# A change to a kernel

A Trainium2 kernel in raw Bass. Each change is traced through the code before it is run; then its result is given, and at the end why.

## The inputs

From the reference program:

~~~python
kernel_name = 'mk_xattn_ffn_d2_seqx_r4_8f4743'
~~~

The reference program's inputs, by name, type and shape:

~~~text
x: float32 [4, 1024, 256]
ctx_1024: float32 [4, 77, 256]
mask_BxSxS2_ik0: int32 [4, 1024, 77]
L0_xattn_Wq: float32 [256, 256]
L0_xattn_bq: float32 [256]
L0_xattn_Wk: float32 [256, 256]
L0_xattn_bk: float32 [256]
L0_xattn_Wv: float32 [256, 256]
L0_xattn_bv: float32 [256]
L0_xattn_Wo: float32 [256, 256]
L0_xattn_bo: float32 [256]
L0_ffn_W1: float32 [256, 1024]
L0_ffn_b1: float32 [1024]
L0_ffn_quantum_phases: float32 [1024]
L0_ffn_quantum_weights_real: float32 [1024]
L0_ffn_quantum_weights_imag: float32 [1024]
L0_ffn_W2: float32 [1024, 256]
L0_ffn_b2: float32 [256]
L1_xattn_W_kv: float32 [256, 512]
L1_xattn_b_kv: float32 [512]
L1_xattn_W_q: float32 [256, 256]
L1_xattn_b_q: float32 [256]
L1_xattn_W_o: float32 [256, 256]
L1_xattn_b_o: float32 [256]
L1_ffn_w_gate: float32 [704, 256]
L1_ffn_w_up: float32 [704, 256]
L1_ffn_w_down: float32 [256, 704]
~~~

## The kernel

This version passes the check below. Parts that the changes do not touch are left out, as marked.

~~~python
from contextlib import ExitStack
import concourse.bass as bass
from concourse import mybir
P = 128
ALU = mybir.AluOpType
ACT = mybir.ActivationFunctionType
AX = mybir.AxisListType
# ... lines 8 to 13 stand in the diff
KC = D // P
R = S // P
T = B * R
HK = H * KV
NCH = -(-HK // P)
HKP = NCH * P
CH = [c * P // KV for c in range(NCH)]
NJ = 3
VW = HD + 1
QB = 16
NF1 = -(-FF1 // P)
# ... lines 25 to 30 left out
GU_COLS = 2 * NF1 * D
W4_COLS = GU_COLS + KC * NF1 * P
W4_PIECES = 8
PIECE = W4_COLS // W4_PIECES
PB = PIECE // QB
C_BQ, C_BK, C_BV, C_B1, C_TH, C_WR, C_WI, C_END = 0, 4, 8, 12, 20, 28, 36, 44
def valid(t, n=T):
    return not isinstance(t, int) or 0 <= t < n
def wait(eng, sem, count):
    if not isinstance(count, int) or count > 0:
        eng.wait_ge(sem, count)
# ... lines 42 to 52 left out
def build(nc, x_in, ctx_in, mask_in, att0_in, att1_in, w1_in, w2_in, w4_in, cols_in, rows_in,
          blockmask_in, headmask_in, ident_in, out):
    with ExitStack() as ctx:
        def sb(name, shape, dt=F32):
            return ctx.enter_context(nc.sbuf_tensor(name, shape, dt))
        def sem(name):
            return ctx.enter_context(nc.semaphore(name))
        x = sb("x", [P, T, D])
        ident = sb("ident", [P, P])
        identb = sb("identb", [P, P], BF16)
        keyident = sb("keyident", [KV, 6 * KV], BF16)
        cols = sb("cols", [P, C_END])
        rows = sb("rows", [P, 3, D])
        blockmask = sb("blockmask", [P, NCH * NJ])
        headmask = sb("headmask", [P, 8])
        ctxc = sb("ctxc", [P, KC, B, 3 * KV])
        kT = sb("kT", [P, KC, B * KV])
        wat = [sb(f"wat{l}", [P, KC, 4 * D + HD]) for l in range(2)]
        kblk = sb("kblk", [P, B, KC, 8 * KV])
        vblk = sb("vblk", [P, B, NCH * NJ * VW])
# ... lines 73 to 86 stand in the diff
        in_x0, in_x, in_w1, in_mask, in_ffn, in_w4 = (
            sem(n) for n in ("in_x0", "in_x", "in_w1", "in_mask", "in_ffn", "in_w4"))
        w4_max, w4_scale, w4_inv, w4_scaled, w4_val, w4_exp, w4_pow, w4_sum, w4_round, w4_done = (
# ... lines 90 to 106 stand in the diff
            for k in range(KC):
                mm = nc.tensor.matmul(self.psK[h][:, 0:B * KV], wat[:, k, D + h * P:D + (h + 1) * P],
                                      ctxc[:, k, :, 0:KV], start=(k == 0), stop=(k == KC - 1))
            mm.then_inc(self.k_mm, 1)
        for k in range(KC):
            mm = nc.tensor.matmul(self.psB[:, 0:D],
                                  cols[:, C_BV + 2 * l + k:C_BV + 2 * l + k + 1].broadcast_to([P, P]),
                                  wat[:, k, 2 * D:3 * D], start=(k == 0), stop=(k == KC - 1))
        mm.then_inc(self.bias_mm, 1)
        for b in range(B):
            if b >= 2:
                pe.wait_ge(self.vblk_done, b - 1)
            for c in range(NCH):
                off, v0 = (c * P) % KV, 3 * D + CH[c] * HD
                for k in range(KC):
                    mm = nc.tensor.matmul(self.psV[b % 2][:, c * NJ * HD:(c + 1) * NJ * HD],
                                          ctxc[:, k, b, off:off + P], wat[:, k, v0:v0 + NJ * HD],
                                          start=(k == 0), stop=(k == KC - 1))
            mm.then_inc(self.v_mm, 1)
    def on_scalar(self, act):
        for h in range(KC):
            act.wait_ge(self.k_mm, h + 1)
            self.nc.scalar.activation(self.g["kT"][:, h, :], self.psK[h][:, 0:B * KV], ACT.Identity,
                                      bias=self.g["cols"][:, C_BK + 2 * self.l + h:C_BK + 2 * self.l + h + 1]
# ... lines 131 to 133 left out
        ve.tensor_tensor(self.g["kblk"][:, b, h, :].rearrange("p (n k) -> p n k", n=8),
                         self.g["kT"][:, h, b * KV:(b + 1) * KV].unsqueeze(1).broadcast_to([P, 8, KV]),
                         self.g["headmask"][:, :].unsqueeze(2).broadcast_to([P, 8, KV]),
                         ALU.mult).then_inc(self.kblk_done, 1)
# ... lines 138 to 140 left out
    def on_vector(self, dve):
# ... lines 142 to 149 left out
        for b in range(B):
# ... lines 151 to 154 left out
            nc.vector.tensor_tensor(vb[:, :, 0:HD],
                                    self.psV[b % 2][:, 0:NCH * NJ * HD].rearrange("p (n w) -> p n w", w=HD),
                                    g["blockmask"][:, :].unsqueeze(2).broadcast_to([P, NCH * NJ, HD]),
                                    ALU.mult).then_inc(self.vblk_done, 1)
def first_blocks(nc, sem, g):
    x, ident, identb, keyident, cols, wat = (g[n] for n in ("x", "ident", "identb", "keyident", "cols", "wat"))
    expo, coef, thb = g["expo"], g["coef"], g["thb"]
    with ExitStack() as ctx:
        def ps(name, shape, dt=F32):
            return ctx.enter_context(nc.psum_tensor(name, shape, dt))
        ang = ctx.enter_context(nc.sbuf_tensor("ang", [P, 4, 16], F32))
        blocks = ContextBlocks(nc, sem, g, 0, [ps(f"psK{h}", [P, 512]) for h in range(KC)],
                               [ps(f"psV{n}", [P, 512]) for n in range(2)], ps("psB", [P, 512]))
        in_const, in_ctx, in_w0, ang_link, ang_ready, sin_ready = (
            sem(n) for n in ("in_const", "in_ctx", "in_w0", "ang_link", "ang_ready", "sin_ready"))
        with nc.Block() as block:
            @block.sync
            def _(sp):
                ctx_in = g["ctx_in"].rearrange("(k p) (b n) -> k p b n", p=P, b=B)
                for rep in range(3):
                    for k in range(KC):
                        sp.dma_start(g["ctxc"][:, k, :, rep * KV:(rep + 1) * KV], ctx_in[k]).then_inc(in_ctx, 16)
                sp.dma_start(wat[0][:], g["att0_in"].rearrange("(k p) n -> p k n", p=P)).then_inc(in_w0, 16)
                xv = g["x_in"].rearrange("b (p r) d -> b p r d", r=R)
                sp.dma_start(x[:, 0:R, :], xv[0]).then_inc(g["in_x0"], 16)
# ... lines 180 to 187 stand in the diff
                                 g["mask_in"][b].rearrange("(p r) k -> p (r k)", r=R)).then_inc(g["in_mask"], 16)
                sp.dma_start(wat[1][:], g["att1_in"].rearrange("(k p) n -> p k n", p=P)).then_inc(g["in_w1"], 16)
            @block.tensor
            def _(pe):
                pe.wait_ge(in_ctx, 16 * 6)
                pe.wait_ge(in_const, 16 * 5)
                pe.wait_ge(in_w0, 16)
                blocks.on_tensor(pe)
            @block.scalar
            def _(act):
                for dst, src in ((cols, "cols_in"), (g["headmask"], "headmask_in"), (g["rows"], "rows_in"),
                                 (g["blockmask"], "blockmask_in"), (ident, "ident_in")):
                    act.dma_start(dst[:], g[src]).then_inc(in_const, 16)
# ... lines 201 to 205 left out
            def _(pool):
                nc.gpsimd.memset(expo[:, 0:1], -0.5)
                nc.gpsimd.memset(expo[:, 1:2], 1e-5)
                pool.wait_ge(in_const, 16 * 5)
                nc.gpsimd.tensor_copy(identb[:], ident[:])
# ... lines 211 to 214 left out
            def _(dve):
# ... lines 216 to 235 left out
                link(nc.vector.tensor_tensor(cs, ang[:, 3, 8:16], cols[:, C_WR:C_WR + 8], ALU.mult))
                link(nc.vector.tensor_tensor(sn, ang[:, 3, 0:8], cols[:, C_WI:C_WI + 8], ALU.mult))
                link(nc.vector.tensor_tensor(sn, sn, cs, ALU.add))
                link(nc.vector.scalar_tensor_tensor(coef[:], sn, 0.1, cols[:, C_WI:C_WI + 8], ALU.mult, ALU.mult))
                blocks.on_vector(dve)
def w4_scales(nc, dve, g, n):
    piece = g["w4"][:, n * PIECE:(n + 1) * PIECE].rearrange("p (b q) -> p b q", q=QB)
    sc, inv, neg = (g["w4scale"][:, j, n, :] for j in range(3))
    nc.vector.tensor_reduce(sc, piece, AX.X, ALU.max, apply_absolute_value=True).then_inc(g["w4_max"], 1)
    dve.wait_ge(g["w4_max"], n + 1)
    nc.vector.tensor_scalar(sc, sc, 1.0 / 6.0, 1e-12, ALU.mult, ALU.max).then_inc(g["w4_scale"], 1)
    dve.wait_ge(g["w4_scale"], n + 1)
    nc.vector.reciprocal(inv, sc).then_inc(g["w4_inv"], 1)
    nc.vector.tensor_scalar(neg, sc, -1.0, None, ALU.mult)
    dve.wait_ge(g["w4_inv"], n + 1)
    nc.vector.tensor_scalar(inv, inv, 1.0 - 2.0 ** -22, None, ALU.mult).then_inc(g["w4_scaled"], 1)
def w4_scale_up(nc, pool, g, n):
    piece = g["w4"][:, n * PIECE:(n + 1) * PIECE].rearrange("p (b q) -> p b q", q=QB)
    pool.wait_ge(g["w4_scaled"], n + 1)
# ... lines 255 to 270 stand in the diff
    nc.gpsimd.tensor_tensor(piece, w, piece, ALU.subtract).then_inc(g["w4_round"], 1)
    pool.wait_ge(g["w4_round"], n + 1)
    piece = piece.rearrange("p (b q) -> p b q", q=QB)
# ... lines 274 to 287 stand in the diff
        for m in range(2):
            for k in range(KC):
# ... lines 290 to 299 stand in the diff
                pe.wait_ge(g["in_w1"], 16)
                blocks.on_tensor(pe)
                for b in range(B):
                    if b >= 2:
                        pe.wait_ge(mb_done, b - 1)
                    for r in range(R):
                        t = b * R + r
                        mm = nc.tensor.transpose(psM[b % 2][:, r * P:(r + 1) * P], mb[:, t * KV:(t + 1) * KV],
                                                 identb[:])
                    mm.then_inc(mb_mm, 1)
                pe.wait_ge(blocks.kT_ready, KC)
                pe.wait_ge(blocks.bias_done, 1)
# ... lines 312 to 317 stand in the diff
            @block.scalar
            def _(act):
                blocks.on_scalar(act)
                for b in range(B):
                    act.wait_ge(mb_mm, b + 1)
# ... lines 323 to 335 stand in the diff
    wat, kblk, vblk = g["wat"][l], g["kblk"], g["vblk"]
    scale = float(HD) ** -0.5
    ROW = 2 * l
    with ExitStack() as ctx:
        def sb(name, shape, dt=F32):
            return ctx.enter_context(nc.sbuf_tensor(f"a{l}_{name}", shape, dt))
        def ps(name, shape, dt=F32):
            return ctx.enter_context(nc.psum_tensor(f"a{l}_{name}", shape, dt))
        def sm(name):
            return sem(f"a{l}_{name}")
        st = sb("st", [P, 2, 6])
        mv = sb("mv", [P, 2, 2])
        rstd = sb("rstd", [P, 2, 1])
        xhat = sb("xhat", [P, 2, D])
        xTs = sb("xTs", [P, 2, KC * P])
# ... lines 351 to 355 left out
        on = sb("on", [P, 2, D])
# ... lines 357 to 361 left out
        psY = ps("psY", [P, 512])
        pad_set, st_set, mv_ready, ve_set, rstd_ready, xhat_ready, bias_added = (sm(n) for n in (
            "pad_set", "st_set", "mv_ready", "ve_set", "rstd_ready", "xhat_ready", "bias_added"))
        xT_mm, xT_copied, q_mm, q_copied, score_mm, mx_set, shifted_ready, prob_mm, prob_ready = (sm(n) for n in (
            "xT_mm", "xT_copied", "q_mm", "q_copied", "score_mm", "mx_set", "shifted_ready", "prob_mm", "prob_ready"))
        pv_mm, rden_set, on_ready, oT_mm, oT_copied, y_mm, x_done = (sm(n) for n in (
            "pv_mm", "rden_set", "on_ready", "oT_mm", "oT_copied", "y_mm", "x_done"))
        FIRST, LAST, LOOP_FROM, LOOP_TO = -3, T + 2, 5, T - 3
# ... lines 370 to 558 left out
def ffn_sine(nc, sem, g):
    x, ident, cols, rows, expo = (g[n] for n in ("x", "ident", "cols", "rows", "expo"))
    w1, w2, coef, thb = g["w1"], g["w2"], g["coef"], g["thb"]
    G = 4
    NG = T // G
    NF = FF0 // P
    N = G * P
    AHEAD = 3
    with ExitStack() as ctx:
        def sb(name, shape, dt=F32):
            return ctx.enter_context(nc.sbuf_tensor(f"s_{name}", shape, dt))
        def ps(name, shape, dt=F32):
            return ctx.enter_context(nc.psum_tensor(f"s_{name}", shape, dt))
        def sm(name):
            return sem(f"s_{name}")
        st = sb("st", [P, G, 6])
        mv = sb("mv", [P, G, 2])
        rstd = sb("rstd", [P, G, 1])
        xhat = sb("xhat", [P, G, D])
        xTs = sb("xTs", [P, 2, KC, N])
# ... lines 579 to 582 left out
        hid = sb("hid", [P, 4, N])
        psH = [ps(f"psH{n}", [P, N]) for n in range(4)]
        psY = [ps(f"psY{n}", [P, 2, D]) for n in range(2)]
        psX = [ps(f"psX{n}", [P, G, P]) for n in range(KC)]
        st_set, mv_ready, ve_set, rstd_ready, xhat_ready, bias_added, xT_mm, xT_copied = (sm(n) for n in (
            "st_set", "mv_ready", "ve_set", "rstd_ready", "xhat_ready", "bias_added", "xT_mm", "xT_copied"))
        h_mm, arg_ready, turn_set, turns_set, red_set, red_ready, sine_ready, pre_ready, hid_ready = (
            sm(n) for n in ("h_mm", "arg_ready", "turn_set", "turns_set", "red_set", "red_ready", "sine_ready",
                            "pre_ready", "hid_ready"))
        hid_used, x_done = sm("hid_used"), sm("x_done")
        FIRST, LAST, LOOP_FROM, LOOP_TO = -1, NG + 1, 1, NG - 1
        def at(s, f):
            return s + f // NF, f % NF
        with nc.Block() as block:
            @block.vector
            def _(dve):
                def residual(s):
                    wait(dve, hid_used, NF * (s + 1))
                    wait(dve, bias_added, G * (s + 1))
                    for b in range(2):
                        xs = x[:, bass.ds(s * G + 2 * b, 2), :]
                        nc.vector.tensor_tensor(xs, xs, psY[b][:], ALU.add).then_inc(x_done, 1)
                def normalise(s, q):
                    t = s * G + q
                    wait(dve, rstd_ready, t + 1)
                    wait(dve, xT_mm, s)
                    nc.vector.tensor_scalar(xhat[:, q, :], x[:, t, :], mv[:, q, 0:1], rstd[:, q, :],
                                            ALU.subtract, ALU.mult).then_inc(xhat_ready, 1)
                def step(s, u):
# ... lines 612 to 623 stand in the diff
                            wait(dve, sine_ready, n + 1)
                            wait(dve, hid_ready, n - 1)
                            nc.vector.scalar_tensor_tensor(pre[:, f1 % 2, :], sine[:, f1 % 2, :],
                                                           coef[:, f1:f1 + 1], psH[f1 % 4][:], ALU.mult, ALU.add
                                                           ).then_inc(pre_ready, 1)
                        if f < 2 and valid(s + 1, NG):
                            for q in (2 * f, 2 * f + 1):
                                nc.vector.bn_stats(st[:, q, :], x[:, (s + 1) * G + q, :]).then_inc(st_set, 1)
                            wait(dve, st_set, (s + 1) * G + 2 * f + 2)
                        s2, f2 = at(s, f + AHEAD)
                        if valid(s2, NG):
# ... lines 635 to 637 left out
                            nc.vector.tensor_scalar(k, a, 1.0 / TWO_PI, MAGIC, ALU.mult, ALU.add
                                                    ).then_inc(turn_set, 1)
                            wait(dve, turn_set, n + 1)
                            nc.vector.tensor_scalar(k, k, MAGIC, -TWO_PI, ALU.subtract, ALU.mult
                                                    ).then_inc(turns_set, 1)
                            wait(dve, turns_set, n + 1)
                            nc.vector.tensor_tensor(a, a, k, ALU.add).then_inc(red_set, 1)
                            wait(dve, red_set, n + 1)
                            nc.vector.tensor_scalar(a, a, PI_IN, -PI_IN, ALU.min, ALU.max).then_inc(red_ready, 1)
                        if valid(s + 1, NG):
                            if f < 2:
                                for q in (2 * f, 2 * f + 1):
                                    nc.vector.bn_aggr(mv[:, q, :], st[:, q, :]).then_inc(mv_ready, 1)
# ... lines 651 to 653 left out
                run_steps(dve, step, FIRST, LAST, LOOP_FROM, LOOP_TO)
            @block.gpsimd
            def _(pool):
                def step(s, u):
                    if valid(s + 1, NG):
                        for q in range(G):
                            t = (s + 1) * G + q
                            wait(pool, mv_ready, t + 1)
                            nc.gpsimd.tensor_tensor(rstd[:, q, :], mv[:, q, 1:2], expo[:, 1:2], ALU.add).then_inc(ve_set, 1)
                            wait(pool, ve_set, t + 1)
                            nc.gpsimd.tensor_tensor(rstd[:, q, :], rstd[:, q, :], expo[:, 0:1], ALU.pow
                                                    ).then_inc(rstd_ready, 1)
                        for q in range(G):
                            t = (s + 1) * G + q
# ... lines 668 to 681 stand in the diff
                def step(s, u):
                    for f in range(NF):
                        if valid(s, NG):
                            n = NF * s + f
                            wait(act, pre_ready, n + 1)
                            wait(act, hid_used, n - 3)
                            nc.scalar.activation(hid[:, f % 4, :], pre[:, f % 2, :], ACT.Relu,
                                                 bias=cols[:, C_B1 + f:C_B1 + f + 1]).then_inc(hid_ready, 1)
                        s1, f1 = at(s, f + 1)
                        if valid(s1, NG):
# ... lines 692 to 696 left out
                        if f == 4 and valid(s + 1, NG):
                            wait(act, xT_mm, s + 2)
                            for k in range(KC):
                                last = nc.scalar.copy(xTs[:, 1 - u, k, :], psX[k][:].rearrange("p q n -> p (q n)"))
                            last.then_inc(xT_copied, 1)
                        s2, f2 = at(s, f + AHEAD)
                        if valid(s2, NG):
# ... lines 704 to 710 left out
            def _(pe):
                pe.wait_ge(g["in_ffn"], 32)
                def step(s, u):
                    for f in range(NF):
                        s2, f2 = at(s, f + AHEAD)
                        if valid(s2, NG):
                            n = NF * s2 + f2
                            if f2 == 0:
                                wait(pe, xT_copied, s2 + 1)
                            wait(pe, pre_ready, n - 3)
                            for k in range(KC):
                                mm = nc.tensor.matmul(psH[f2 % 4][:], w1[:, k, f2 * P:(f2 + 1) * P],
                                                      xTs[:, u if f + AHEAD < NF else 1 - u, k, :],
                                                      start=(k == 0), stop=(k == KC - 1))
                            mm.then_inc(h_mm, 1)
                        if valid(s, NG):
                            wait(pe, hid_ready, NF * s + f + 1)
                            for q in range(G):
                                if f == 0 and q % 2 == 0:
                                    wait(pe, x_done, 2 * (s - 1) + q // 2 + 1)
                                mm = nc.tensor.matmul(psY[q // 2][:, q % 2, :], hid[:, f % 4, q * P:(q + 1) * P],
                                                      w2[:, f, :], start=(f == 0 and q % 2 == 0),
                                                      stop=(f == NF - 1), skip_group_check=True)
                            mm.then_inc(hid_used, 1)
                        if f == 3 and valid(s + 1, NG):
                            wait(pe, xhat_ready, G * (s + 2))
                            for k in range(KC):
                                for q in range(G):
                                    mm = nc.tensor.transpose(psX[k][:, q, :], xhat[:, q, k * P:(k + 1) * P], ident[:])
# ... lines 740 to 746 stand in the diff
    with ExitStack() as ctx:
        def sb(name, shape, dt=F32):
            return ctx.enter_context(nc.sbuf_tensor(f"f_{name}", shape, dt))
        def ps(name, shape, dt=F32):
            return ctx.enter_context(nc.psum_tensor(f"f_{name}", shape, dt))
        def sm(name):
            return sem(f"f_{name}")
# ... lines 754 to 784 stand in the diff
            return ap.unsqueeze(2).broadcast_to([P, n, QB])
# ... lines 786 to 841 stand in the diff
                        wait(dve, quant["h"]["val_ready"], i - 1)
                        nc.vector.tensor_tensor(hid[:, u, :].rearrange("p (m n) -> p m n", m=2),
# ... lines 844 to 850 stand in the diff
            @block.gpsimd
            def _(pool):
                def scale_up(k, src, t, u):
                    q = quant[k]
                    wait(pool, q["scaled_ready"], t + 1)
                    nc.gpsimd.tensor_tensor(blocks(q["val"][:, u, :]), blocks(src), spread(q["inv"][:, u, :], q["n"]),
                                            ALU.mult).then_inc(q["val_ready"], 1)
                def scale_down(k, t, u, used, count):
                    q = quant[k]
                    wait(pool, q["round_ready"], t + 1)
                    wait(pool, used, count)
                    nc.gpsimd.tensor_tensor(blocks(q["res"][:, u, 0:q["n"] * QB]), blocks(q["val"][:, u, :]),
# ... lines 863 to 883 stand in the diff
                def step(i, u):
                    v = 1 - u
                    if valid(i):
                        wait(act, gu_mm, 2 * i + 1)
                        wait(act, hid_ready, i - 1)
                        nc.scalar.activation(silu[:, u, :].rearrange("p (m n) -> p m n", m=2), psG[:, :, 0:HALF],
                                             ACT.Silu).then_inc(silu_ready, 1)
                    if valid(i + 1):
# ... lines 892 to 898 stand in the diff
                            wait(act, hT_mm, 2 * t + n + 1)
                            if n == 0:
# ... lines 901 to 929 stand in the diff
                        mm.then_inc(xT_mm, 1)
                    if valid(i - 2):
                        t = i - 2
                        wait(pe, pad_set, 2)
                        wait(pe, quant["h"]["res_ready"], t + 1)
                        for n, (c0, c1) in enumerate(HT):
                            wait(pe, hT_copied, 2 * (t - 1) + n + 1)
                            for c in range(c0, c1):
                                mm = nc.tensor.transpose(psT[n][:, (c - c0) * P:(c - c0 + 1) * P],
                                                         quant["h"]["res"][:, u, c * P:(c + 1) * P], ident[:])
                            mm.then_inc(hT_mm, 1)
                        wait(pe, x_done, t)
                        for n, (c0, c1) in enumerate(HT):
                            wait(pe, hT_copied, 2 * t + n + 1)
                            for c in range(c0, c1):
                                mm = nc.tensor.matmul(psY[:, 0:D], hTs[:, u, c * P:(c + 1) * P], wdT[:, c, :],
                                                      start=(c == 0), stop=(c == NF1 - 1))
                        mm.then_inc(y_mm, 1)
                run_steps(pe, step, FIRST, LAST, LOOP_FROM, LOOP_TO)
            @block.sync
            def _(sp):
                for t in range(0, T, OUT_TILES):
# ... lines 952 to 1009 left out
~~~

## The check

Each version is built for the chip and then run in the instruction-level simulator with its race detector on. The run must end, and the outputs must be finite and agree with the reference within bounds. A version can fail by a data race, a semaphore race, a deadlock, NaN or inf, wrong values, a read of memory that it has not written, or a refusal by the build. The simulator fills memory that was never written with NaN and refuses most reads of bytes that still belong to an earlier tile.

## Change 1, to the kernel above

~~~diff
--- before.py
+++ after.py
@@ -8,6 +8,7 @@
 F32 = mybir.dt.float32
 BF16 = mybir.dt.bfloat16
 I32 = mybir.dt.int32
+F32R = mybir.dt.float32r
 B, S, D, KV = 4, 1024, 256, 77
 H, HD = 16, 16
 FF0, FF1 = 1024, 704
@@ -73,14 +74,8 @@
         mask = sb("mask", [P, T * KV], I32)
         mb = sb("mb", [P, T * KV], BF16)
         mbT = sb("mbT", [KV, T * P], BF16)
-        wff = sb("wff", [P, KC * 2 * FF1 + NF1 * D])
-        w1 = wff[:, 0:KC * FF0].rearrange("p (k n) -> p k n", k=KC)
-        w2 = wff[:, KC * FF0:KC * FF0 + FF0 // P * D].rearrange("p (k n) -> p k n", k=FF0 // P)
-        wguT = wff[:, 0:KC * 2 * FF1].rearrange("p (k n) -> p k n", k=KC)
-        wdT = wff[:, KC * 2 * FF1:].rearrange("p (c n) -> p c n", c=NF1)
         w4 = sb("w4", [P, W4_COLS])
         w4scale = sb("w4scale", [P, 3, W4_PIECES, PB])
-        w4pow = sb("w4pow", [P, 2, PIECE])
         expo = sb("expo", [P, 2])
         coef = sb("coef", [P, 8])
         thb = sb("thb", [P, 8])
@@ -90,17 +85,23 @@
             sem(n) for n in ("w4_max", "w4_scale", "w4_inv", "w4_scaled", "w4_val", "w4_exp", "w4_pow", "w4_sum",
                              "w4_round", "w4_done"))
         g = locals()
-        first_blocks(nc, sem, g)
-        attention(nc, sem, 0, g)
-        ffn_sine(nc, sem, g)
+        with ExitStack() as early:
+            g["w1"] = early.enter_context(nc.sbuf_tensor("w1", [P, KC, FF0], F32))
+            g["w2"] = early.enter_context(nc.sbuf_tensor("w2", [P, FF0 // P, D], F32))
+            g["w4pow"] = early.enter_context(nc.sbuf_tensor("w4pow", [P, 4, PIECE], F32))
+            first_blocks(nc, sem, g)
+            attention(nc, sem, 0, g)
+            ffn_sine(nc, sem, g)
+        g["wgu"] = ctx.enter_context(nc.sbuf_tensor("wgu", [P, 2, KC, 2 * FF1], F32R))
+        g["wdT"] = ctx.enter_context(nc.sbuf_tensor("wdT", [P, NF1, D], F32))
         second_blocks(nc, sem, g)
         attention(nc, sem, 1, g)
         ffn_fp4(nc, sem, g)
 class ContextBlocks:
     def __init__(self, nc, sem, g, l, psK, psV, psB):
         self.nc, self.g, self.l, self.psK, self.psV, self.psB = nc, g, l, psK, psV, psB
-        for n in ("k_mm", "kT_ready", "kblk_done", "v_mm", "vblk_done", "bias_mm", "bias_done"):
-            self.__dict__[n] = sem(f"b{l}_{n}")
+        self.k_mm, self.kT_ready, self.kblk_done, self.v_mm, self.vblk_done, self.bias_mm, self.bias_done = (
+            sem(f"b{l}_{n}") for n in ("k_mm", "kT_ready", "kblk_done", "v_mm", "vblk_done", "bias_mm", "bias_done"))
     def on_tensor(self, pe):
         nc, l, ctxc, wat, cols = self.nc, self.l, self.g["ctxc"], self.g["wat"][self.l], self.g["cols"]
         for h in range(KC):
@@ -180,8 +181,8 @@
                 for b in range(1, B):
                     sp.dma_start(x[:, b * R:(b + 1) * R, :], xv[b]).then_inc(g["in_x"], 16)
                 w1v, w2v = (g[n].rearrange("(k p) n -> p k n", p=P) for n in ("w1_in", "w2_in"))
-                sp.dma_start(g["w1"], w1v).then_inc(g["in_ffn"], 16)
-                sp.dma_start(g["w2"], w2v).then_inc(g["in_ffn"], 16)
+                sp.dma_start(g["w1"][:], w1v).then_inc(g["in_ffn"], 16)
+                sp.dma_start(g["w2"][:], w2v).then_inc(g["in_ffn"], 16)
                 sp.dma_start(g["w4"][:], g["w4_in"]).then_inc(g["in_w4"], 16)
                 for b in range(B):
                     sp.dma_start(g["mask"][:, b * R * KV:(b + 1) * R * KV],
@@ -255,16 +256,16 @@
     nc.gpsimd.tensor_tensor(piece, piece, g["w4scale"][:, 1, n, :].unsqueeze(2).broadcast_to([P, PB, QB]),
                             ALU.mult).then_inc(g["w4_val"], 1)
 def w4_powers(nc, dve, g, n):
-    piece, w = g["w4"][:, n * PIECE:(n + 1) * PIECE], g["w4pow"][:, n % 2, :]
+    piece, w = g["w4"][:, n * PIECE:(n + 1) * PIECE], g["w4pow"][:, n % 4, :]
     dve.wait_ge(g["w4_val"], n + 1)
-    if n >= 2:
-        dve.wait_ge(g["w4_round"], n - 1)
+    if n >= 4:
+        dve.wait_ge(g["w4_round"], n - 3)
     nc.vector.tensor_scalar(w.bitcast(I32), piece.bitcast(I32), 0x7F800000, 0x00400000, ALU.bitwise_and,
                             ALU.bitwise_or).then_inc(g["w4_exp"], 1)
     dve.wait_ge(g["w4_exp"], n + 1)
     nc.vector.tensor_scalar(w, w, 1.5, 2.0 ** 22, ALU.max, ALU.mult).then_inc(g["w4_pow"], 1)
 def w4_rounding(nc, pool, g, n):
-    piece, w = g["w4"][:, n * PIECE:(n + 1) * PIECE], g["w4pow"][:, n % 2, :]
+    piece, w = g["w4"][:, n * PIECE:(n + 1) * PIECE], g["w4pow"][:, n % 4, :]
     pool.wait_ge(g["w4_pow"], n + 1)
     nc.gpsimd.tensor_tensor(piece, w, piece, ALU.add).then_inc(g["w4_sum"], 1)
     pool.wait_ge(g["w4_sum"], n + 1)
@@ -274,14 +275,14 @@
     nc.gpsimd.tensor_tensor(piece, piece, g["w4scale"][:, 2, n, :].unsqueeze(2).broadcast_to([P, PB, QB]),
                             ALU.mult).then_inc(g["w4_done"], 1)
 def second_blocks(nc, sem, g):
-    ident, identb, mb, mbT, w4, wguT, wdT = (g[n] for n in ("ident", "identb", "mb", "mbT", "w4", "wguT", "wdT"))
+    ident, identb, mb, mbT, w4, wgu, wdT = (g[n] for n in ("ident", "identb", "mb", "mbT", "w4", "wgu", "wdT"))
     with ExitStack() as ctx:
         def ps(name, shape, dt=F32):
             return ctx.enter_context(nc.psum_tensor("m_" + name, shape, dt))
         psX = [ps(f"psX{n}", [P, 512]) for n in range(4)]
         psM = [ps(f"psM{n}", [KV, 8 * P], BF16) for n in range(2)]
         blocks = ContextBlocks(nc, sem, g, 1, psX[0:2], [ps(f"psV{n}", [P, 512]) for n in range(2)], psX[2])
-        mb_mm, mb_done, w_mm, w_copied = sem("mb_mm"), sem("mb_done"), sem("w_mm"), sem("w_copied")
+        mb_mm, mb_done, w_mm, w_copied, w_low = (sem(n) for n in ("mb_mm", "mb_done", "w_mm", "w_copied", "w_low"))
         gu = w4[:, 0:GU_COLS].rearrange("p (m j k) -> p m j k", m=2, j=NF1)
         dn = w4[:, GU_COLS:].rearrange("p (j n) -> p j n", j=KC)
         groups = []
@@ -290,10 +291,11 @@
                 for j0 in (0, 3):
                     n = min(3 * P, FF1 - j0 * P)
                     groups.append(([gu[:, m, j, k * P:(k + 1) * P] for j in range(j0, j0 + 3)],
-                                   wguT[:, k, m * FF1 + j0 * P:m * FF1 + j0 * P + n], n))
+                                   [wgu[:, part, k, m * FF1 + j0 * P:m * FF1 + j0 * P + n] for part in range(2)],
+                                   n))
         for c in range(0, NF1, 2):
             groups.append(([dn[:, j, q * P:(q + 1) * P] for q in (c, c + 1) for j in range(KC)],
-                           wdT[:, c:c + 2, :].rearrange("p c n -> p (c n)"), 4 * P))
+                           [wdT[:, c:c + 2, :].rearrange("p c n -> p (c n)")], 4 * P))
         with nc.Block() as block:
             @block.tensor
             def _(pe):
@@ -312,6 +314,7 @@
                 for n, (srcs, _, _) in enumerate(groups):
                     if n >= 4:
                         pe.wait_ge(w_copied, n - 3)
+                        pe.wait_ge(w_low, n - 3)
                     for q, src in enumerate(srcs):
                         mm = nc.tensor.transpose(psX[n % 4][:, q * P:(q + 1) * P], src, ident[:])
                     mm.then_inc(w_mm, 1)
@@ -323,13 +326,18 @@
                     nc.scalar.copy(mbT[:, b * R * P:(b + 1) * R * P], psM[b % 2][:]).then_inc(mb_done, 1)
                 for n, (_, dst, cnt) in enumerate(groups):
                     act.wait_ge(w_mm, n + 1)
-                    nc.scalar.copy(dst, psX[n % 4][:, 0:cnt]).then_inc(w_copied, 1)
+                    nc.scalar.copy(dst[0], psX[n % 4][:, 0:cnt]).then_inc(w_copied, 1)
             @block.gpsimd
             def _(pool):
                 blocks.on_gpsimd(pool)
             @block.vector
             def _(dve):
                 blocks.on_vector(dve)
+                for n, (_, dst, cnt) in enumerate(groups):
+                    if len(dst) == 2:
+                        dve.wait_ge(w_copied, n + 1)
+                        nc.vector.tensor_tensor(dst[1], psX[n % 4][:, 0:cnt], dst[0].bitcast(F32), ALU.subtract
+                                                ).then_inc(w_low, 1)
 def attention(nc, sem, l, g):
     x, ident, keyident, mbT, cols, rows, expo = (
         g[n] for n in ("x", "ident", "keyident", "mbT", "cols", "rows", "expo"))
@@ -612,12 +620,14 @@
                     for f in range(NF):
                         if f == 0 and valid(s - 1, NG):
                             residual(s - 1)
+                        if isinstance(s, int) and s == -1 and f >= 4:
+                            if f == 4:
+                                dve.wait_ge(g["in_w4"], 16)
+                            w4_scales(nc, dve, g, 2 * (f - 4))
+                            w4_scales(nc, dve, g, 2 * (f - 4) + 1)
                         if isinstance(s, int) and s == 0:
-                            if f == 0:
-                                dve.wait_ge(g["in_w4"], 16)
-                            w4_scales(nc, dve, g, f)
-                        if isinstance(s, int) and s == NG - 1:
-                            w4_powers(nc, dve, g, f)
+                            for n in {3: (0, 1), 4: (2, 3), 5: (4,), 6: (5, 6), 7: (7,)}.get(f, ()):
+                                w4_powers(nc, dve, g, n)
                         s1, f1 = at(s, f + 1)
                         if valid(s1, NG):
                             n = NF * s1 + f1
@@ -668,14 +678,15 @@
                             wait(pool, xhat_ready, t + 1)
                             nc.gpsimd.tensor_tensor(x[:, t, :], x[:, t, :], rows[:, 1, :], ALU.add
                                                     ).then_inc(bias_added, 1)
+                    if isinstance(s, int) and s == -1:
+                        for n in range(W4_PIECES):
+                            w4_scale_up(nc, pool, g, n)
                     if isinstance(s, int) and s == 0:
                         for n in range(W4_PIECES):
-                            w4_scale_up(nc, pool, g, n)
+                            w4_rounding(nc, pool, g, n)
+                    if isinstance(s, int) and s == NG - 1:
                         pool.wait_ge(g["in_mask"], 16 * B)
                         nc.gpsimd.tensor_scalar(g["mb"][:], g["mask"][:], 0.0, MASKED, ALU.is_equal, ALU.mult)
-                    if isinstance(s, int) and s == NG - 1:
-                        for n in range(W4_PIECES):
-                            w4_rounding(nc, pool, g, n)
                 run_steps(pool, step, FIRST, LAST, LOOP_FROM, LOOP_TO)
             @block.scalar
             def _(act):
@@ -740,7 +751,7 @@
                             mm.then_inc(xT_mm, 1)
                 run_steps(pe, step, FIRST, LAST, LOOP_FROM, LOOP_TO)
 def ffn_fp4(nc, sem, g):
-    x, ident, expo, wguT, wdT, out = (g[n] for n in ("x", "ident", "expo", "wguT", "wdT", "out"))
+    x, ident, expo, wgu, wdT, out = (g[n] for n in ("x", "ident", "expo", "wgu", "wdT", "out"))
     NX, NH = D // QB, FF1 // QB
     HALF = FF1 // 2
     OUT_TILES = 4
@@ -754,31 +765,38 @@
         st = sb("st", [P, 2, 6])
         mv = sb("mv", [P, 2, 2])
         rstd = sb("rstd", [P, 2, 1])
+        shift = sb("shift", [P, 2, 1])
         xhat = sb("xhat", [P, 2, D])
-        xTs = sb("xTs", [P, 2, KC * P])
+        xTs = sb("xTs", [P, 2, 2, KC * P], F32R)
         silu = sb("silu", [P, 2, FF1])
         hid = sb("hid", [P, 2, FF1])
         hTs = sb("hTs", [P, 2, NF1 * P])
-        quant = {}
+        quant, taken = {}, 0
+        old = g["kblk"][:].rearrange("p b k n -> p (b k n)")
         for kind, n, pad in (("x", NX, D), ("h", NH, NF1 * P)):
-            quant[kind] = dict(n=n, val=sb(kind + "val", [P, 2, n * QB]), pow=sb(kind + "pow", [P, 2, n * QB]),
-                               res=sb(kind + "res", [P, 2, pad]), am=sb(kind + "am", [P, 2, n]),
-                               inv=sb(kind + "inv", [P, 2, n]), neg=sb(kind + "neg", [P, 2, n]),
+            quant[kind] = dict(n=n, am=sb(kind + "am", [P, 2, n]), inv=sb(kind + "inv", [P, 2, n]),
+                               neg=sb(kind + "neg", [P, 2, n]),
                                **{e: sm(f"{kind}_{e}") for e in (
                                    "am_set", "scale_set", "inv_set", "scaled_ready", "val_ready", "exp_set",
-                                   "pow_set", "sum_set", "round_ready", "res_ready")})
+                                   "pow_ready", "sum_set", "round_ready", "res_ready")})
+            for part, width in (("val", n * QB), ("pow", n * QB), ("res", pad)):
+                if kind == "x":
+                    quant[kind][part] = sb(kind + part, [P, 2, width])
+                else:
+                    quant[kind][part] = old[:, taken:taken + 2 * width].rearrange("p (u n) -> p u n", u=2)
+                    taken += 2 * width
         psG = ps("psG", [P, 2, 512])
         psU = ps("psU", [P, 2, 512])
         psT = [ps(f"psT{n}", [P, 512]) for n in range(2)]
         psX = ps("psX", [P, 512])
         psY = ps("psY", [P, 512])
         HT = [(0, 3), (3, 6)]
-        pad_set, st_set, mv_ready, ve_set, rstd_ready, xhat_ready = (sm(n) for n in (
-            "pad_set", "st_set", "mv_ready", "ve_set", "rstd_ready", "xhat_ready"))
-        xT_mm, xT_copied, gu_mm, silu_ready, hid_ready, hT_mm, hT_copied, y_mm, x_done, stored = (sm(n) for n in (
-            "xT_mm", "xT_copied", "gu_mm", "silu_ready", "hid_ready", "hT_mm", "hT_copied", "y_mm", "x_done",
-            "stored"))
-        FIRST, LAST, LOOP_FROM, LOOP_TO = -4, T + 2, 5, T - 5
+        pad_set, st_set, mv_ready, ve_set, rstd_ready, shift_ready, xhat_ready = (sm(n) for n in (
+            "pad_set", "st_set", "mv_ready", "ve_set", "rstd_ready", "shift_ready", "xhat_ready"))
+        xT_mm, xT_high, xT_low, gu_mm, silu_ready, hid_ready, hT_mm, hT_copied, y_mm, x_done, stored = (
+            sm(n) for n in ("xT_mm", "xT_high", "xT_low", "gu_mm", "silu_ready", "hid_ready", "hT_mm",
+                            "hT_copied", "y_mm", "x_done", "stored"))
+        FIRST, LAST, LOOP_FROM, LOOP_TO = -5, T + 3, 5, T - 5
         def blocks(ap):
             return ap.rearrange("p (b q) -> p b q", q=QB)
         def spread(ap, n):
@@ -786,56 +804,45 @@
         with nc.Block() as block:
             @block.vector
             def _(dve):
-                def scales(k, src, t, u):
+                def largest(k, src, t, u):
                     q = quant[k]
+                    wait(dve, q["res_ready"], t - 1)
                     nc.vector.tensor_reduce(q["am"][:, u, :], blocks(src), AX.X, ALU.max,
                                             apply_absolute_value=True).then_inc(q["am_set"], 1)
+                def scale(k, t, u):
+                    q = quant[k]
                     wait(dve, q["am_set"], t + 1)
                     nc.vector.tensor_scalar(q["am"][:, u, :], q["am"][:, u, :], 1.0 / 6.0, 1e-12, ALU.mult, ALU.max
                                             ).then_inc(q["scale_set"], 1)
+                def inverse(k, t, u):
+                    q = quant[k]
                     wait(dve, q["scale_set"], t + 1)
-                    wait(dve, q["res_ready"], t - 1)
                     nc.vector.reciprocal(q["inv"][:, u, :], q["am"][:, u, :]).then_inc(q["inv_set"], 1)
                     nc.vector.tensor_scalar(q["neg"][:, u, :], q["am"][:, u, :], -1.0, None, ALU.mult)
+                def lowered(k, t, u):
+                    q = quant[k]
                     wait(dve, q["inv_set"], t + 1)
                     nc.vector.tensor_scalar(q["inv"][:, u, :], q["inv"][:, u, :], 1.0 - 2.0 ** -22, None, ALU.mult
                                             ).then_inc(q["scaled_ready"], 1)
-                def rounding(k, t, u):
+                def exponents(k, t, u):
                     q = quant[k]
+                    wait(dve, q["val_ready"], t + 1)
+                    nc.vector.tensor_scalar(q["pow"][:, u, :].bitcast(I32), q["val"][:, u, :].bitcast(I32), 0x7F800000,
+                                            0x00400000, ALU.bitwise_and, ALU.bitwise_or).then_inc(q["exp_set"], 1)
+                def powers(k, t, u):
+                    q = quant[k]
+                    wait(dve, q["exp_set"], t + 1)
+                    nc.vector.tensor_scalar(q["pow"][:, u, :], q["pow"][:, u, :], 1.5, 2.0 ** 22, ALU.max, ALU.mult
+                                            ).then_inc(q["pow_ready"], 1)
+                def rounding(t, u):
+                    q = quant["h"]
                     v, w = q["val"][:, u, :], q["pow"][:, u, :]
-                    wait(dve, q["val_ready"], t + 1)
-                    nc.vector.tensor_scalar(w.bitcast(I32), v.bitcast(I32), 0x7F800000, 0x00400000,
-                                            ALU.bitwise_and, ALU.bitwise_or).then_inc(q["exp_set"], 1)
-                    wait(dve, q["exp_set"], t + 1)
-                    nc.vector.tensor_scalar(w, w, 1.5, 2.0 ** 22, ALU.max, ALU.mult).then_inc(q["pow_set"], 1)
-                    wait(dve, q["pow_set"], t + 1)
+                    wait(dve, q["pow_ready"], t + 1)
                     nc.vector.tensor_tensor(v, w, v, ALU.add).then_inc(q["sum_set"], 1)
                     wait(dve, q["sum_set"], t + 1)
                     nc.vector.tensor_tensor(v, w, v, ALU.subtract).then_inc(q["round_ready"], 1)
                 def step(i, u):
                     v = 1 - u
-                    if valid(i - 1):
-                        rounding("h", i - 1, v)
-                    if valid(i + 2):
-                        rounding("x", i + 2, u)
-                    if valid(i + 4):
-                        nc.vector.bn_stats(st[:, u, :], x[:, i + 4, :]).then_inc(st_set, 1)
-                        wait(dve, st_set, i + 5)
-                    if valid(i + 3):
-                        t = i + 3
-                        wait(dve, rstd_ready, t + 1)
-                        wait(dve, quant["x"]["val_ready"], t - 1)
-                        nc.vector.tensor_scalar(xhat[:, v, :], x[:, t, :], mv[:, v, 0:1], rstd[:, v, :],
-                                                ALU.subtract, ALU.mult).then_inc(xhat_ready, 1)
-                    if valid(i + 4):
-                        nc.vector.bn_aggr(mv[:, u, :], st[:, u, :]).then_inc(mv_ready, 1)
-                    if valid(i + 3):
-                        wait(dve, xhat_ready, i + 4)
-                        scales("x", xhat[:, v, :], i + 3, v)
-                    if valid(i - 2):
-                        t = i - 2
-                        wait(dve, y_mm, t + 1)
-                        nc.vector.tensor_tensor(x[:, t, :], x[:, t, :], psY[:, 0:D], ALU.add).then_inc(x_done, 1)
                     if valid(i):
                         wait(dve, silu_ready, i + 1)
                         wait(dve, gu_mm, 2 * i + 2)
@@ -844,7 +851,45 @@
                                                 silu[:, u, :].rearrange("p (m n) -> p m n", m=2),
                                                 psU[:, :, 0:HALF], ALU.mult).then_inc(hid_ready, 1)
                         wait(dve, hid_ready, i + 1)
-                        scales("h", hid[:, u, :], i, u)
+                        largest("h", hid[:, u, :], i, u)
+                    if valid(i - 3):
+                        wait(dve, y_mm, i - 2)
+                        nc.vector.tensor_tensor(x[:, i - 3, :], x[:, i - 3, :], psY[:, 0:D], ALU.add
+                                                ).then_inc(x_done, 1)
+                    if valid(i):
+                        scale("h", i, u)
+                    if valid(i + 5):
+                        nc.vector.bn_stats(st[:, v, :], x[:, i + 5, :]).then_inc(st_set, 1)
+                    if valid(i):
+                        inverse("h", i, u)
+                        lowered("h", i, u)
+                    if valid(i + 2):
+                        exponents("x", i + 2, u)
+                    if valid(i + 1):
+                        wait(dve, xT_high, i + 2)
+                        nc.vector.tensor_tensor(xTs[:, v, 1, :], psX[:, 0:KC * P], xTs[:, v, 0, :].bitcast(F32),
+                                                ALU.subtract).then_inc(xT_low, 1)
+                    if valid(i + 4):
+                        wait(dve, rstd_ready, i + 5)
+                        wait(dve, xhat_ready, i + 3)
+                        nc.vector.tensor_scalar(shift[:, u, :], mv[:, u, 0:1], rstd[:, u, :], -1.0, ALU.mult,
+                                                ALU.mult).then_inc(shift_ready, 1)
+                    if valid(i + 5):
+                        wait(dve, st_set, i + 6)
+                    if valid(i + 2):
+                        powers("x", i + 2, u)
+                    if valid(i + 5):
+                        nc.vector.bn_aggr(mv[:, v, :], st[:, v, :]).then_inc(mv_ready, 1)
+                    if valid(i + 3):
+                        wait(dve, xhat_ready, i + 4)
+                        largest("x", xhat[:, v, :], i + 3, v)
+                        scale("x", i + 3, v)
+                        inverse("x", i + 3, v)
+                        lowered("x", i + 3, v)
+                    if valid(i):
+                        exponents("h", i, u)
+                        powers("h", i, u)
+                        rounding(i, u)
                 for u in range(2):
                     nc.vector.memset(quant["h"]["res"][:, u, FF1:], 0.0).then_inc(pad_set, 1)
                 run_steps(dve, step, FIRST, LAST, LOOP_FROM, LOOP_TO)
@@ -863,21 +908,28 @@
                                             spread(q["neg"][:, u, :], q["n"]), ALU.mult).then_inc(q["res_ready"], 1)
                 def step(i, u):
                     v = 1 - u
-                    if valid(i - 1):
-                        scale_down("h", i - 1, v, hT_mm, 2 * (i - 2))
+                    if valid(i):
+                        scale_up("h", hid[:, u, :], i, u)
                     if valid(i + 2):
+                        q = quant["x"]
+                        a, w = q["val"][:, u, :], q["pow"][:, u, :]
+                        wait(pool, q["pow_ready"], i + 3)
+                        nc.gpsimd.tensor_tensor(a, w, a, ALU.add).then_inc(q["sum_set"], 1)
+                        wait(pool, q["sum_set"], i + 3)
+                        nc.gpsimd.tensor_tensor(a, w, a, ALU.subtract).then_inc(q["round_ready"], 1)
                         scale_down("x", i + 2, u, xT_mm, i + 1)
-                    if valid(i + 4):
-                        t = i + 4
-                        wait(pool, mv_ready, t + 1)
-                        nc.gpsimd.tensor_tensor(rstd[:, u, :], mv[:, u, 1:2], expo[:, 1:2], ALU.add).then_inc(ve_set, 1)
-                        wait(pool, ve_set, t + 1)
-                        nc.gpsimd.tensor_tensor(rstd[:, u, :], rstd[:, u, :], expo[:, 0:1], ALU.pow
+                    if valid(i + 5):
+                        wait(pool, mv_ready, i + 6)
+                        wait(pool, xhat_ready, i + 4)
+                        nc.gpsimd.tensor_tensor(rstd[:, v, :], mv[:, v, 1:2], expo[:, 1:2], ALU.add
+                                                ).then_inc(ve_set, 1)
+                        wait(pool, ve_set, i + 6)
+                        nc.gpsimd.tensor_tensor(rstd[:, v, :], rstd[:, v, :], expo[:, 0:1], ALU.pow
                                                 ).then_inc(rstd_ready, 1)
                     if valid(i + 3):
                         scale_up("x", xhat[:, v, :], i + 3, v)
                     if valid(i):
-                        scale_up("h", hid[:, u, :], i, u)
+                        scale_down("h", i, u, hT_mm, 2 * (i - 1))
                 run_steps(pool, step, FIRST, LAST, LOOP_FROM, LOOP_TO)
             @block.scalar
             def _(act):
@@ -892,7 +944,7 @@
                         t = i + 1
                         wait(act, xT_mm, t + 1)
                         wait(act, gu_mm, 2 * (t - 1))
-                        nc.scalar.copy(xTs[:, v, :], psX[:, 0:KC * P]).then_inc(xT_copied, 1)
+                        nc.scalar.copy(xTs[:, v, 0, :], psX[:, 0:KC * P]).then_inc(xT_high, 1)
                     if valid(i - 2):
                         t = i - 2
                         for n, (c0, c1) in enumerate(HT):
@@ -901,29 +953,36 @@
                                 wait(act, y_mm, t - 1)
                             nc.scalar.copy(hTs[:, u, c0 * P:c1 * P], psT[n][:, 0:(c1 - c0) * P]
                                            ).then_inc(hT_copied, 1)
+                    if valid(i + 4):
+                        t = i + 4
+                        wait(act, shift_ready, t + 1)
+                        wait(act, quant["x"]["val_ready"], t - 1)
+                        nc.scalar.activation(xhat[:, u, :], x[:, t, :], ACT.Identity, bias=shift[:, u, :],
+                                             scale=rstd[:, u, :]).then_inc(xhat_ready, 1)
                 run_steps(act, step, FIRST, LAST, LOOP_FROM, LOOP_TO)
             @block.tensor
             def _(pe):
                 def step(i, u):
                     v = 1 - u
                     if valid(i):
-                        wait(pe, xT_copied, i + 1)
+                        wait(pe, xT_low, i + 1)
                         for m, dst in enumerate((psG, psU)):
                             if m == 0:
                                 wait(pe, silu_ready, i)
                             else:
                                 wait(pe, hid_ready, i)
                             for h in range(2):
-                                for k in range(KC):
-                                    n0 = m * FF1 + h * HALF
-                                    mm = nc.tensor.matmul(dst[:, h, 0:HALF], xTs[:, u, k * P:(k + 1) * P],
-                                                          wguT[:, k, n0:n0 + HALF], start=(k == 0),
-                                                          stop=(k == KC - 1))
+                                n0 = m * FF1 + h * HALF
+                                terms = [(k, a, b) for k in range(KC) for a, b in ((1, 0), (0, 1), (0, 0))]
+                                for n, (k, a, b) in enumerate(terms):
+                                    mm = nc.tensor.matmul(dst[:, h, 0:HALF], xTs[:, u, a, k * P:(k + 1) * P],
+                                                          wgu[:, b, k, n0:n0 + HALF], start=(n == 0),
+                                                          stop=(n == len(terms) - 1))
                             mm.then_inc(gu_mm, 1)
                     if valid(i + 1):
                         t = i + 1
                         wait(pe, quant["x"]["res_ready"], t + 1)
-                        wait(pe, xT_copied, t)
+                        wait(pe, xT_low, t)
                         for k in range(KC):
                             mm = nc.tensor.transpose(psX[:, k * P:(k + 1) * P],
                                                      quant["x"]["res"][:, v, k * P:(k + 1) * P], ident[:])
~~~

### Trace

1. Diff by hunk.
- Constants: `F32R`.
- Buffers: `wff` and the permanent `w4pow` go. `w1`, `w2`, `w4pow` (4 slots) live in `early`; `wgu` [P,2,KC,1408] F32R and `wdT` follow.
- `ContextBlocks`: semaphores are assigned by tuple.
- DMAs of `w1`, `w2`: now take `[:]`.
- `w4_powers`, `w4_rounding`: slot n % 4, `w4_round` wait n-3.
- `second_blocks`: destination lists, `w_low`, and a vector loop for the low parts.
- `ffn_sine`: scales move to s=-1, powers and rounding to s=0, the mask conversion to s=7.
- `ffn_fp4`: `shift`, F32R `xTs` with two parts, h quantiser buffers inside `kblk`, `xT_high`/`xT_low`, FIRST -5, LAST T+3, steps reordered on vector and gpsimd, `xhat` on scalar, x rounding on gpsimd, three matmul terms per k.

2. Space. T=32, NF1=6, PIECE=576. Permanent buffers in bytes: x 32768, ident to headmask 5092, ctxc 7392, kT 2464, wat 16640, kblk 19712, vblk 8160, mask 9856, mb 4928, mbT 8192, w4 18432, w4scale 3456, small ones 72: 137164. Early adds 8192+8192+9216=25600, late adds 22528+6144=28672, giving 165836 for the second half. The Trainium skill's SBUF page leaves about 208 KiB (212992) after the descriptor scratch. `ffn_fp4` adds 31216, reaching 197052. Attention 1 has about 47,000 left, 6656 less than before; some of its allocations are left out, so that total cannot be formed. The printed lines show no overflow.

3. Are the early buffers safe to drop? `w1` and `w2` are read by tensor after `in_ffn` 32. `w4pow` is last read by gpsimd at s=0. All of this ends inside the Block of `ffn_sine`, and `wgu` is first written in the next Block. The scoped buffers of each phase are handed over the same way. Names: `g["w1"]` is stored before `first_blocks` reads it, and `g["wgu"]` before `second_blocks`.

4. w4 at s=-1. f=4..7 run pieces (0,1),(2,3),(4,5),(6,7), after `in_w4`. Gpsimd at s=-1 runs `w4_scale_up` 0..7 after its rstd and bias work. Vector waits for nothing later in that gpsimd step, so there is no cycle.

5. Powers at s=0: f=3 (0,1), f=4 (2,3), f=5 (4), f=6 (5,6), f=7 (7). Piece 4 waits for `w4_round` 1. Gpsimd reaches rounding only after `xhat_ready` for all of s+1. Could `normalise` come after f=5? Its calling lines are left out, but tensor at f==3 waits `xhat_ready, G * (s + 2)` before its f=4 `h_mm`. Vector needs that `h_mm` at f=4 ahead of the place where `normalise` stands, so a working kernel has them done by f=3. Piece 7 needs `w4_round` 4, from pieces 0..3, whose powers finished at f=4. Slot 0 is rewritten only after piece 0's subtract. s=0 lies before the loop 1..6.

6. `second_blocks`. The groups are 2*2*2=8 with two destinations, then 3 with one. `w_low` reaches 8; tensor's last wait is at n=10, for 7. For n=4, `w_low` 1 and `w_copied` 1 free psX[0]. Vector reads psX[n%4] after `w_copied` n+1, so scalar and vector never read one bank together. Vector starts this after `on_vector`, whose producers precede the groups on tensor and scalar. Columns 0..383 and 384..703 per m fill all 1408 in both parts. The subtract has one PSUM input and writes 4-byte data to SBUF.

7. Loop bounds in `ffn_fp4`. `ffn_sine` uses LOOP_TO NG-1 with s+1 valid, so the bound is exclusive. Here i=5..26: i+5 is at most 31 and i-3 at least 2. The last step is i=34, with residual 31. The first is i=-5, with `bn_stats` of tile 0 in slot v.

8. Vector and gpsimd, step i.
- `bn_aggr` of i+5 overwrites mv[v]. Gpsimd's read for i+3 is covered by `rstd_ready` i+5, waited at the shift.
- shift[u] was last read by scalar for i+2; `xhat_ready` i+3 covers it.
- rstd[v] on gpsimd: `xhat_ready` i+4 covers scalar's read for i+3.
- x `inv`, `neg`, slot v: `largest` waits `res_ready` i+2, so tile i+1 is scaled down.
- x `pow` slot u for i+2: that same wait, one step earlier, covered tile i's rounding.
- h `inv`: `val_ready` i-1 before the product. h `neg`: `res_ready` i-1.

Each same-engine dependent read on vector has its wait (among them `am_set`, `scale_set`, `inv_set`, `exp_set`, `pow_ready`, `sum_set`). The skill's Vector page says queue order alone does not make a read after write safe, and these waits meet that.

9. Scalar: xhat[u] for i+4 waits `val_ready` i+3, so tile i+2 was consumed by gpsimd; vector's `largest` precedes that through `scaled_ready`. Bias -mean*rstd with scale rstd gives the same normalisation up to rounding, and both operands are [P,1].

10. psX and xTs. For t=i+1, tensor waits `xT_low` t before the transposes, so both readers of t-1 are done. Scalar waits `gu_mm` 2(t-1), freeing the slot of t-2. Vector waits `xT_high` t+1, inheriting that. Matmul i waits `xT_low` i+1. Middle trip i=10: tile 10's low part came in vector step 9, and vector step 10 needs `xT_high` 12 from tile 11's transpose, which needs x `res_ready` 12 from gpsimd step 9. No cycle.

11. Could the h chain in one step lock? Vector `lowered` gives gpsimd `scale_up`, which is first in its step and gives vector `exponents("h")`. Between them vector needs, among others, `rstd_ready` i+5 (gpsimd step i-1), `xT_high` i+2 (scalar, before its shift wait) and `xhat_ready` i+4 (scalar step i-1). Gpsimd `scale_down` h waits `hT_mm` 2(i-1), which tensor step i gives from `res_ready` i-1. Tensor's psY write waits `x_done` i-2, from vector step i's residual, which needs `y_mm` i-2 from tensor step i-1. All edges point backwards.

12. `kblk` reuse: 1408+1408+1536=4352 of 4928 floats. Its readers are in attention 1. The pad 704..767 is memset and guarded by `pad_set` 2. Each semaphore here has one incrementing engine: x `sum_set` and `round_ready` gpsimd, the h ones vector.

13. Matmul: both operands are F32R with rounded producers and an F32 output of 352 columns in one bank. The terms low*high, high*low, high*high have start on the first and stop on the sixth. Only low*low is dropped, which is negligible if the high part keeps about half the mantissa. The Trainium skill does not give fp32r's width.

14. Weighing. No ordering, slot or count fault follows from the printed lines. The riskiest new access is vector's second read of psX beside scalar's, closed by `wait(dve, xT_high, i + 2)` and `wait(pe, xT_low, t)`. What remains open is F32R precision or legality and the unseen attention space. The forecast is a pass.

Verdict before the run: it passes the check (chance of passing: 84 in 100).

### Result

The version passed the check.

## Why change 1 passed

A near version failed with a data race:

~~~text
RaceCondition: Single-core race (core 0)
WRITE(f_rstd) without proper synchronization with prior op READ(f_rstd) which is Activation instruction #682, but this WRITE is only synchronized with Activation instructions through #681.
Prior Instruction I-5963 : ACT Activation wait:S[f_shift_ready]>=1 out=[dt.float32@f_xhat_set:[[512, 128], [1, 256]]] in=[dt.float32@x_set:[[8192, 128], [1, 256]], dt.float32@f_shift_set:[[2, 128], [1, 1]], dt.float32@f_rstd_set:[[2, 128], [1, 1]], 0] func=ActivationFunctionType.Identity  update:S[f_xhat_ready]++1
[cut]
~~~

From that version to this one (the hunks that bear on the fault; 4 others are left out):

~~~diff
--- before.py
+++ after.py
@@ -921,4 +921,5 @@
                     if valid(i + 5):
                         wait(pool, mv_ready, i + 6)
+                        wait(pool, xhat_ready, i + 4)
                         nc.gpsimd.tensor_tensor(rstd[:, v, :], mv[:, v, 1:2], expo[:, 1:2], ALU.add
                                                 ).then_inc(ve_set, 1)
~~~

The weak point is the two-slot `rstd`. In step i, gpsimd writes `rstd[:, v, :]` for tile i+5, and scalar's Identity activation in step i-1 reads the same slot for tile i+3. The wait `wait(pool, xhat_ready, i + 4)` orders the two, because that count means tile i+3's activation has completed.

The near version lacks this wait. Its message names a WRITE of `f_rstd` against an earlier READ by Activation #682, synchronised only through #681. The prior instruction waits `S[f_shift_ready]>=1`, so it is tile 0's activation. The write is likely tile 2's, in step i=-3.

At i=-3, `mv_ready` 3 does not help. Before that `bn_aggr`, vector's `wait(dve, xhat_ready, i+3)` asks for 0, and its wait for 1 comes after it. The added pool wait asks for exactly 1.

The deciding rule comes from the message and the code: a rewrite of a slot must be ordered after its last reader on another engine, and here `mv_ready` does not prove that scalar's activation for tile i+3 has completed. The 4 other hunks between the two versions are not printed, and their separate effect was not run.

The trace in hindsight. The forecast was right. Step 8 decided it: it lists `xhat_ready i+4` as covering scalar's read for i+3, the near version's fault. Step 14 instead ranks psX as the riskiest access; its quoted waits do close psX.

Step 11 is false in "All edges point backwards": tensor step i waits `x_done` i-2 from vector step i, and gpsimd step i waits `hT_mm` from tensor step i. No cycle follows. That residual waits `y_mm` i-2 from tensor step i-1, and the `gu_mm` 2i+2 that vector waits for ahead of it is given by tensor step i before its `x_done` wait.

Step 5 rests on left-out `normalise` and `h_mm` lines, step 7 on the unseen `run_steps`. The pass settles attention space, F32R acceptance by the build, and accuracy within the bounds; it settles nothing about the chip.

To carry over. When a reader of a double-buffered operand moves to another engine, as the normalisation moved to scalar here, check that the slot's next writer waits on that reader's completion. Test it in the first trips, where indirect waits can still ask for 0.
